# A change to a kernel

A Trainium2 kernel in Tile. Each change is traced through the code before it is run; then its result is given, and at the end why.

## The inputs

From the reference program:

~~~python
kernel_name = 'mk_conv_attn_hybrid_d2_conv_nhwc256_2e4f96'
~~~

The reference program's inputs, by name, type and shape:

~~~text
x: float32 [8, 56, 56, 256]
L0_conv_qkv_w: float32 [768, 256]
L0_conv_qkv_b: float32 [768]
L0_conv_lepe_w: float32 [256, 1, 3, 3]
L0_conv_lepe_b: float32 [256]
L0_conv_out_w: float32 [256, 256]
L0_conv_out_b: float32 [256]
L1_attn_Wq: float32 [256, 256]
L1_attn_bq: float32 [256]
L1_attn_Wk: float32 [256, 256]
L1_attn_bk: float32 [256]
L1_attn_Wv: float32 [256, 256]
L1_attn_bv: float32 [256]
L1_ffn_U_i: float32 [256, 256]
L1_ffn_V_i: float32 [256, 256]
L1_ffn_b_i: float32 [256]
L1_ffn_U_f: float32 [256, 256]
L1_ffn_V_f: float32 [256, 256]
L1_ffn_b_f: float32 [256]
L1_ffn_U_c: float32 [256, 256]
L1_ffn_V_c: float32 [256, 256]
L1_ffn_b_c: float32 [256]
L1_ffn_U_o: float32 [256, 256]
L1_ffn_V_o: float32 [256, 256]
L1_ffn_b_o: float32 [256]
~~~

## The kernel

This version passes the check below.

~~~python
from contextlib import ExitStack
import concourse.bass as bass
import concourse.tile as tile
from concourse import mybir
from concourse._compat import with_exitstack
from concourse.masks import make_identity
F32 = mybir.dt.float32
U32 = mybir.dt.uint32
AF = mybir.ActivationFunctionType
ALU = mybir.AluOpType
AX = mybir.AxisListType
PSUM = bass.MemoryType.PSUM
DRAM = bass.MemoryType.DRAM
SP = mybir.EngineType.SP
P = 128
C = 256
NWIN = 7
R = 8
W = NWIN * R
S = R * R
NREG = NWIN * NWIN
ROW = NWIN * S
N = NREG * S
HD = C // 8
TOPK = 4
KEYS = TOPK * S
ROUNDS = KEYS // 8 // 8
QB = 112
NQB = ROW // QB
NBLK = N // QB
HALO = 3
KB = QB + 2 * HALO
LINES = ROW + 2 * W
LEAD = QB + HALO
TB = 16
XB = 8
SLOTS = 4
PRIORITY = 3000
GATES = 3
J = 4
UJ = C // J
GJ = GATES * UJ
SCALE = 1.0 / 16.0
REPLACED = -3.0e38
MASKED = -1.0e30
def _rsqrt(nc, out, var, eps, mhalf):
    nc.gpsimd.tensor_scalar(out, var, eps, None, ALU.add)
    nc.gpsimd.tensor_tensor(out, out, mhalf, ALU.pow)
def _halve(nc, t, views):
    for v in views:
        for g in (0, 2):
            w = v.rearrange("p (j g u) -> p j g u", g=GATES, u=UJ)[:, :, g, :]
            nc.vector.tensor_scalar(w, w, 0.5, None, ALU.mult)
@with_exitstack
def _layers(ctx: ExitStack, tc, a, out):
    x, xt, xh = a["x"], a["xt"], a["xh"]
    nc = tc.nc
    nb = x.shape[0]
    const = ctx.enter_context(tc.tile_pool(name="const", bufs=1))
    images_p = ctx.enter_context(tc.tile_pool(name="images", bufs=nb))
    rowp = ctx.enter_context(tc.tile_pool(name="row", bufs=2))
    keep = ctx.enter_context(tc.tile_pool(name="keep", bufs=2))
    one = ctx.enter_context(tc.tile_pool(name="one", bufs=1))
    work = ctx.enter_context(tc.tile_pool(name="work", bufs=3))
    two = ctx.enter_context(tc.tile_pool(name="two", bufs=2))
    small = ctx.enter_context(tc.tile_pool(name="small", bufs=6))
    image = ctx.enter_context(tc.tile_pool(name="image", bufs=1))
    rwork = ctx.enter_context(tc.tile_pool(name="r_work", bufs=3))
    dram = ctx.enter_context(tc.tile_pool(name="dram", bufs=1, space=DRAM))
    ps_sc = ctx.enter_context(tc.tile_pool(name="ps_sc", bufs=2, space=PSUM))
    ps_pt = ctx.enter_context(tc.tile_pool(name="ps_pt", bufs=1, space=PSUM))
    ps_av = ctx.enter_context(tc.tile_pool(name="ps_av", bufs=1, space=PSUM))
    ps_mm = ctx.enter_context(tc.tile_pool(name="ps_mm", bufs=2, space=PSUM))
    ps_r = ctx.enter_context(tc.tile_pool(name="ps_r", bufs=1, space=PSUM))
    def bank():
        return ps_mm.tile([P, 512], F32, name="mm")
    ident = const.tile([P, P], F32, name="ident")
    make_identity(nc, ident)
    mhalf = const.tile([P, NQB + 1], F32, name="mhalf")
    nc.vector.memset(mhalf, -0.5)
    grp = const.tile([P, P], F32, name="grp")
    nc.gpsimd.memset(grp, 0.125)
    for mult, base, step in ((1, 0, -8), (-1, 7, 8)):
        nc.gpsimd.affine_select(
            out=grp, in_=grp, compare_op=ALU.is_ge, fill=0.0, base=base,
            pattern=[[step, P // 8], [0, 8]], channel_multiplier=mult,
        )
    mask = const.tile([QB, 3, KB], F32, name="mask")
    nc.gpsimd.memset(mask, 0.0)
    for v in range(3):
        bounds = [(-1, 0, 1), (1, 2 * HALO, -1)]
        if v == 0:
            bounds.append((0, -HALO, 1))
        if v == 2:
            bounds.append((0, KB - HALO - 1, -1))
        for mult, base, step in bounds:
            nc.gpsimd.affine_select(
                out=mask[:, v, :], in_=mask[:, v, :], compare_op=ALU.is_ge, fill=MASKED,
                base=base, pattern=[[step, KB]], channel_multiplier=mult,
            )
    def load(name, shape, src):
        t = const.tile(shape, F32, name=name)
        nc.sync.dma_start(t, src)
        return t
    w0 = load("w0", [P, 2, 3 * C], a["w0t"].rearrange("(k p) o -> p k o", p=P))
    b0 = load("b0", [P, 6], a["b0c"])
    cw = load("cw", [P, 2, 9], a["lepe_w"].rearrange("(k p) t -> p k t", p=P))
    cb = load("cb", [P, 2], a["lepe_b"])
    wo = load("wo", [P, 2, C], a["wot"].rearrange("(k p) o -> p k o", p=P))
    w1 = load("w1", [P, 2, 3 * C], a["w1t"].rearrange("(k p) o -> p k o", p=P))
    b1 = load("b1", [P, 4], a["b1c"])
    wu = load("wu", [P, 2, GATES * C], a["ut"].rearrange("(k p) o -> p k o", p=P))
    bv0 = load("bv0", [QB, C], a["bv0"].to_broadcast((QB, C)))
    bo = load("bo", [QB, C], a["bo"].to_broadcast((QB, C)))
    bv1 = load("bv1", [KB, C], a["bv1"].to_broadcast((KB, C)))
    bu = load("bu", [QB, GATES * C], a["br"].to_broadcast((QB, GATES * C)))
    _halve(nc, wu, [wu[:, k, :] for k in range(2)])
    _halve(nc, bu, [bu])
    diag = const.tile([P, 2, 9, P], F32, name="diag")
    for k in range(2):
        for t in range(9):
            nc.vector.tensor_scalar(diag[:, k, t, :], ident, cw[:, k, t : t + 1], None, ALU.mult)
    def norm_and_route(b, im):
        def chunk(p):
            xc = two.tile([P, 2, ROW], F32, name="xchunk")
            nc.sync.dma_start(
                xc, xt[b, :, p * ROW : (p + 1) * ROW].rearrange("(k q) s -> q k s", k=2)
            )
            return xc
        def stats(p):
            if p == 0:
                im["st"] = image.tile([P, 2, NWIN, 6], F32, name="gst")
                im["pool"] = image.tile([P, 2, NREG], F32, name="pool")
            xc = chunk(p)
            for k in range(2):
                nc.vector.bn_stats(im["st"][:, k, p, :], xc[:, k, :])
            nc.vector.tensor_reduce(
                im["pool"][:, :, p * NWIN : (p + 1) * NWIN],
                xc.rearrange("p k (n s) -> p k n s", s=S), AX.X, ALU.add,
            )
        def groups():
            st = im["st"]
            mv = image.tile([P, 2, 2], F32, name="gmv")
            for k in range(2):
                nc.vector.bn_aggr(mv[:, k, :], st[:, k].rearrange("p j s -> p (j s)"))
            im["gm"] = gm = images_p.tile([P, 2, 2], F32, name="gm")
            pm = bank()
            nc.tensor.matmul(pm[:, 0:2], grp, mv[:, :, 0], start=True, stop=True)
            nc.vector.tensor_copy(gm[:, 0, :], pm[:, 0:2])
            d = image.tile([P, 2], F32, name="gd")
            nc.vector.tensor_tensor(d, mv[:, :, 0], gm[:, 0, :], ALU.subtract)
            nc.vector.tensor_tensor(d, d, d, ALU.mult)
            nc.vector.tensor_tensor(d, d, mv[:, :, 1], ALU.add)
            pv = bank()
            nc.tensor.matmul(pv[:, 0:2], grp, d, start=True, stop=True)
            nc.vector.tensor_copy(gm[:, 1, :], pv[:, 0:2])
            im["rs"] = rs = images_p.tile([P, 2], F32, name="grs")
            _rsqrt(nc, rs, gm[:, 1, :], 1e-5, mhalf[:, 0:2])
        def route():
            pool = im["pool"]
            nc.vector.tensor_scalar(pool, pool, 1.0 / S, None, ALU.mult)
            normalize(im, pool)
            qk = image.tile([P, 4, NREG], F32, name="qkr")
            for m in range(4):
                pr = bank()
                for k in range(2):
                    nc.tensor.matmul(
                        pr[:, :NREG], w0[:, k, m * P : (m + 1) * P], pool[:, k, :],
                        start=(k == 0), stop=(k == 1),
                    )
                nc.scalar.activation(
                    qk[:, m, :], pr[:, :NREG], AF.Identity, bias=b0[:, m : m + 1]
                )
            pa = bank()
            for k in range(2):
                nc.tensor.matmul(
                    pa[:NREG, :NREG], qk[:, k, :], qk[:, 2 + k, :],
                    start=(k == 0), stop=(k == 1),
                )
            ar = image.tile([NREG, NREG], F32, name="ar")
            nc.vector.tensor_copy(ar, pa[:NREG, :NREG])
            top = image.tile([NREG, 8], F32, name="atop")
            im["idx"] = idx = images_p.tile([NREG, 8], U32, name="aidx")
            nc.vector.max(top, ar)
            nc.vector.max_index(idx, top, ar)
            im["kd"] = dram.tile([NREG, P, 2 * S], F32, name=f"kd{b}")
            im["vd"] = dram.tile([N, C], F32, name=f"vd{b}")
        def keys_values(p):
            xn = chunk(p)
            normalize(im, xn)
            ks = two.tile([P, NWIN, 2, S], F32, name="ks")
            for m in range(2):
                pk = bank()
                for k in range(2):
                    nc.tensor.matmul(
                        pk[:, :ROW], w0[:, k, C + m * P : C + (m + 1) * P],
                        xn[:, k, :], start=(k == 0), stop=(k == 1),
                    )
                nc.scalar.activation(
                    ks[:, :, m, :], pk[:, :ROW].rearrange("p (q s) -> p q s", s=S),
                    AF.Identity, bias=b0[:, 2 + m : 3 + m],
                )
            nc.sync.dma_start(
                im["kd"][p * NWIN : (p + 1) * NWIN].rearrange("q p s -> p q s"),
                ks.rearrange("p q k s -> p q (k s)"),
            )
            for i in range(NQB):
                pv = bank()
                for k in range(2):
                    nc.tensor.matmul(
                        pv[:QB, :C], xn[:, k, i * QB : (i + 1) * QB], w0[:, k, 2 * C :],
                        start=(k == 0), stop=(k == 1),
                    )
                vs = two.tile([QB, C], F32, name="vs")
                nc.scalar.copy(vs, pv[:QB, :C])
                nc.gpsimd.tensor_tensor(vs, vs, bv0, ALU.add)
                t0 = p * ROW + i * QB
                nc.sync.dma_start(im["vd"][t0 : t0 + QB], vs)
        return (
            [lambda p=p: stats(p) for p in range(NWIN)]
            + [groups, route]
            + [lambda p=p: keys_values(p) for p in range(NWIN)]
        )
    def normalize(im, t):
        for k in range(2):
            nc.vector.tensor_scalar(
                t[:, k, :], t[:, k, :], im["gm"][:, 0, k : k + 1], im["rs"][:, k : k + 1],
                ALU.subtract, ALU.mult,
            )
    def queries_and_lepe(b, p, im, row):
        def queries():
            row["xn"] = xn = one.tile([P, 2, LINES], F32, name="xn")
            nc.sync.dma_start(xn, xh[b, p].rearrange("(k q) s -> q k s", k=2))
            normalize(im, xn)
            row["q"] = q = rowp.tile([P, 2, ROW], F32, name="q")
            for m in range(2):
                pq = bank()
                for k in range(2):
                    nc.tensor.matmul(
                        pq[:, :ROW], w0[:, k, m * P : (m + 1) * P],
                        xn[:, k, :ROW], start=(k == 0), stop=(k == 1),
                    )
                nc.scalar.activation(
                    q[:, m, :], pq[:, :ROW], AF.Identity, bias=b0[:, m : m + 1]
                )
            row["v"] = v = rowp.tile([P, 2, R + 2, W + 2], F32, name="v")
            nc.gpsimd.memset(v[:, :, :, 0:1], 0.0)
            nc.gpsimd.memset(v[:, :, :, W + 1 :], 0.0)
            if p == 0:
                nc.gpsimd.memset(v[:, :, 0, 1 : W + 1], 0.0)
            if p == NWIN - 1:
                nc.gpsimd.memset(v[:, :, R + 1, 1 : W + 1], 0.0)
            row["sum"] = keep.tile([P, 2, R, W], F32, name="sum")
        def values(m):
            xn, v = row["xn"], row["v"]
            wv = w0[:, :, 2 * C + m * P : 2 * C + (m + 1) * P]
            bv = b0[:, 4 + m : 5 + m]
            pv = bank()
            for k in range(2):
                nc.tensor.matmul(
                    pv[:, :ROW], wv[:, k, :], xn[:, k, :ROW],
                    start=(k == 0), stop=(k == 1),
                )
            nc.scalar.activation(
                v[:, m, 1 : R + 1, 1 : W + 1].rearrange("p r (q s) -> p q r s", s=R),
                pv[:, :ROW].rearrange("p (q r s) -> p q r s", r=R, s=R),
                AF.Identity, bias=bv,
            )
            for near, lo, to in ((p - 1, ROW, 0), (p + 1, ROW + W, R + 1)):
                if not 0 <= near < NWIN:
                    continue
                ph = bank()
                for k in range(2):
                    nc.tensor.matmul(
                        ph[:, :W], wv[:, k, :], xn[:, k, lo : lo + W],
                        start=(k == 0), stop=(k == 1),
                    )
                nc.scalar.activation(v[:, m, to, 1 : W + 1], ph[:, :W], AF.Identity, bias=bv)
        def convolve(m):
            pl = bank()
            for t in range(9):
                nc.tensor.matmul(
                    pl[:, :ROW], diag[:, m, t, :],
                    row["v"][:, m, t // 3 : t // 3 + R, t % 3 : t % 3 + W],
                    start=(t == 0), stop=(t == 8),
                )
            nc.scalar.activation(
                row["sum"][:, m].rearrange("p r w -> p (r w)"), pl[:, :ROW], AF.Identity,
                bias=cb[:, m : m + 1],
            )
        return [
            queries,
            lambda: values(0),
            lambda: values(1),
            lambda: convolve(0),
            lambda: convolve(1),
        ]
    def region(n, qi, im, row):
        _, regs = nc.values_load_multi_w_load_instructions(
            im["idx"][n : n + 1, 0:TOPK], engines=[SP], min_val=0, max_val=NREG - 1,
            skip_runtime_bounds_check_because="max_index returns places in 49 columns",
        )
        kg = work.tile([P, TOPK, 2, S], F32, name="kg")
        vg = work.tile([P, 2, C], F32, name="vg")
        for j, reg in enumerate(regs):
            nc.sync.dma_start(
                kg[:, j].rearrange("p k s -> p (k s)"),
                im["kd"][bass.ds(reg, 1)].rearrange("o p s -> p (o s)"),
            )
            nc.sync.dma_start(
                vg[(j % 2) * S : (j % 2 + 1) * S, j // 2, :], im["vd"][bass.ds(reg * S, S), :]
            )
        av = ps_av.tile([P, 2, S], F32, name="av")
        for g in range(4):
            rows = slice(g * HD, (g + 1) * HD)
            sc = ps_sc.tile([P, KEYS], F32, name="sc")
            for k in range(2):
                nc.tensor.matmul(
                    sc[k * S : (k + 1) * S, :], row["q"][rows, k, qi * S : (qi + 1) * S],
                    kg[rows, :, k, :], start=True, stop=True,
                )
            top = small.tile([P, ROUNDS, 8], F32, name="top")
            left = work.tile([P, KEYS], F32, name="left")
            src = sc
            for r in range(ROUNDS):
                nc.vector.max(top[:, r, :], src)
                nc.vector.match_replace(left, top[:, r, :], src, REPLACED)
                src = left
            nmax = small.tile([P, 1], F32, name="nmax")
            nc.gpsimd.tensor_scalar(nmax, top[:, 0, 0:1], -SCALE, None, ALU.mult)
            pe = work.tile([P, KEYS], F32, name="pe")
            nc.scalar.activation(pe, sc, AF.Exp, bias=nmax, scale=SCALE)
            tot = small.tile([P, 1], F32, name="tot")
            nc.vector.scalar_tensor_tensor(
                pe, left, REPLACED, pe, ALU.is_equal, ALU.mult, accum_out=tot
            )
            inv = small.tile([P, 1], F32, name="inv")
            nc.vector.reciprocal(inv, tot)
            nc.scalar.activation(pe, pe, AF.Copy, scale=inv)
            pt = ps_pt.tile([P, 2, P], F32, name="pt")
            for jj in range(2):
                nc.tensor.transpose(pt[:, jj, :], pe[:, jj * P : (jj + 1) * P], ident)
            pts = work.tile([P, 2, P], F32, name="pts")
            nc.scalar.copy(pts, pt)
            for k in range(2):
                for jj in range(2):
                    nc.tensor.matmul(
                        av[rows, k, :], vg[:, jj, k * P + g * HD : k * P + (g + 1) * HD],
                        pts[:, jj, k * S : (k + 1) * S], start=(jj == 0), stop=(jj == 1),
                    )
        def add():
            cols = slice(qi * R, (qi + 1) * R)
            nc.vector.tensor_tensor(
                row["sum"][:, :, :, cols], av.rearrange("p k (r s) -> p k r s", s=R),
                row["sum"][:, :, :, cols], ALU.add,
            )
        return add
    def layer_norm(i, src, mv, rs):
        xl = two.tile([QB, C], F32, name="xln")
        nc.vector.tensor_scalar(
            xl, src, mv[:, i, 0:1], rs[:, i : i + 1], ALU.subtract, ALU.mult
        )
        pt = bank()
        for k in range(2):
            nc.tensor.transpose(
                pt[:, k * QB : (k + 1) * QB], xl[:, k * P : (k + 1) * P], ident[:QB, :QB]
            )
        return pt[:, : 2 * QB].rearrange("p (k t) -> p k t", t=QB)
    def project(b, p, im, row):
        def begin():
            row["x1"] = x1 = keep.tile([QB, NQB, C], F32, name="x1")
            row["xc"] = keep.tile([P, 2, LEAD + ROW + HALO], F32, name="xc")
            row["st"] = small.tile([QB, NQB, 6], F32, name="st")
            row["mv"] = small.tile([QB, NQB, 2], F32, name="mv")
            nc.sync.dma_start(
                x1, x[b, p * ROW : (p + 1) * ROW, :].rearrange("(i t) c -> t i c", t=QB)
            )
            for i in range(NQB):
                nc.gpsimd.tensor_tensor(x1[:, i, :], x1[:, i, :], bo, ALU.add)
        def block(i):
            x1, st, mv = row["x1"], row["st"], row["mv"]
            po = bank()
            for k in range(2):
                nc.tensor.matmul(
                    po[:QB, :C],
                    row["sum"][:, k].rearrange("p r w -> p (r w)")[:, i * QB : (i + 1) * QB],
                    wo[:, k, :], start=(k == 0), stop=(k == 1),
                )
            nc.vector.tensor_tensor(x1[:, i, :], po[:QB, :C], x1[:, i, :], ALU.add)
            nc.vector.bn_stats(st[:, i, :], x1[:, i, :])
            nc.vector.bn_aggr(mv[:, i, :], st[:, i, :])
        def end():
            x1, xc, mv = row["x1"], row["xc"], row["mv"]
            rs = small.tile([QB, NQB], F32, name="rs")
            _rsqrt(nc, rs, mv[:, :, 1], 1e-5, mhalf[:QB, :NQB])
            for i in range(NQB):
                nc.scalar.copy(
                    xc[:, :, LEAD + i * QB : LEAD + (i + 1) * QB],
                    layer_norm(i, x1[:, i, :], mv, rs),
                )
            if p == 0:
                nc.gpsimd.memset(xc[:, :, LEAD - HALO : LEAD], 0.0)
            else:
                nc.gpsimd.tensor_copy(xc[:, :, :LEAD], im["xl"])
            if p == NWIN - 1:
                nc.gpsimd.memset(xc[:, :, LEAD + ROW :], 0.0)
            else:
                im["xl"] = images_p.tile([P, 2, LEAD], F32, name="xl")
                nc.gpsimd.tensor_copy(im["xl"], xc[:, :, ROW : ROW + LEAD])
        return [begin] + [lambda i=i: block(i) for i in range(NQB)] + [end]
    def window_attention(b, p, im, row):
        lo = 0 if p else 1
        hi = NQB + 1 if p == NWIN - 1 else NQB
        def queries_keys():
            xc = row["xc"]
            c0, c1 = lo * QB, hi * QB + 2 * HALO
            row["q1"] = q1 = one.tile([P, 2, LEAD + ROW], F32, name="q1")
            row["k1"] = k1 = one.tile([P, 2, LEAD + ROW + HALO], F32, name="k1")
            for off, t, a0, a1 in ((0, q1, c0 + HALO, c1 - HALO), (2, k1, c0, c1)):
                for m in range(2):
                    for f in range(a0, a1, 512):
                        g = min(f + 512, a1)
                        pq = bank()
                        for k in range(2):
                            nc.tensor.matmul(
                                pq[:, : g - f], w1[:, k, (off + m) * P : (off + m + 1) * P],
                                xc[:, k, f:g], start=(k == 0), stop=(k == 1),
                            )
                        nc.scalar.activation(
                            t[:, m, f:g], pq[:, : g - f], AF.Identity,
                            bias=b1[:, off + m : off + m + 1],
                        )
            row["t2"] = one.tile([QB, NQB + 1, C], F32, name="t2")
            row["st2"] = small.tile([QB, NQB + 1, 6], F32, name="st2")
            row["mv2"] = small.tile([QB, NQB + 1, 2], F32, name="mv2")
        def block(i):
            xc, to = row["xc"], row["t2"]
            x1 = row["x1"][:, i - 1, :] if i else im["x1l"]
            n = NQB * p + i - 1
            pv = bank()
            for k in range(2):
                nc.tensor.matmul(
                    pv[:KB, :C], xc[:, k, i * QB : i * QB + KB], w1[:, k, 2 * C :],
                    start=(k == 0), stop=(k == 1),
                )
            v1 = two.tile([KB, C], F32, name="v1")
            nc.scalar.copy(v1, pv[:KB, :C])
            nc.gpsimd.tensor_tensor(v1, v1, bv1, ALU.add)
            ps = bank()
            for k in range(2):
                nc.tensor.matmul(
                    ps[:QB, :KB], row["q1"][:, k, HALO + i * QB : HALO + (i + 1) * QB],
                    row["k1"][:, k, i * QB : i * QB + KB], start=(k == 0), stop=(k == 1),
                )
            s1 = two.tile([QB, KB], F32, name="s1")
            nc.vector.scalar_tensor_tensor(
                s1, ps[:QB, :KB], SCALE, mask[:, 0 if n == 0 else 2 if n == NBLK - 1 else 1, :],
                ALU.mult, ALU.add,
            )
            nmax = small.tile([QB, 1], F32, name="nmax1")
            nc.vector.tensor_reduce(nmax, s1, AX.X, ALU.max, negate=True)
            tot = small.tile([QB, 1], F32, name="tot1")
            nc.scalar.activation(s1, s1, AF.Exp, bias=nmax, accum_out=tot)
            inv = small.tile([QB, 1], F32, name="inv1")
            nc.vector.reciprocal(inv, tot)
            pt = bank()
            nc.tensor.transpose(pt[:KB, :QB], s1, ident[:QB, :QB])
            p1 = two.tile([KB, QB], F32, name="p1")
            nc.scalar.copy(p1, pt[:KB, :QB])
            po = bank()
            nc.tensor.matmul(po[:QB, :C], p1, v1, start=True, stop=True)
            nc.vector.scalar_tensor_tensor(
                to[:, i, :], po[:QB, :C], inv, x1, ALU.mult, ALU.add
            )
            nc.vector.bn_stats(row["st2"][:, i, :], to[:, i, :])
            nc.vector.bn_aggr(row["mv2"][:, i, :], row["st2"][:, i, :])
        def begin_gates():
            row["rs2"] = small.tile([QB, NQB + 1], F32, name="rs2")
            _rsqrt(
                nc, row["rs2"][:, lo:hi], row["mv2"][:, lo:hi, 1], 1e-5, mhalf[:QB, lo:hi]
            )
            for i in range(lo, hi):
                n = NQB * p + i - 1
                nc.sync.dma_start(t2[n][:, b, :], row["t2"][:, i, :])
            if p < NWIN - 1:
                im["x1l"] = images_p.tile([QB, C], F32, name="x1l")
                nc.gpsimd.tensor_copy(im["x1l"], row["x1"][:, NQB - 1, :])
        def gates(i):
            xl = two.tile([P, 2, QB], F32, name="xlT")
            nc.scalar.copy(xl, layer_norm(i, row["t2"][:, i, :], row["mv2"], row["rs2"]))
            gs = two.tile([QB, GATES * C], F32, name="gs")
            for f, g in ((0, 2 * C), (2 * C, 3 * C)):
                pg = bank()
                for k in range(2):
                    nc.tensor.matmul(
                        pg[:QB, : g - f], xl[:, k, :], wu[:, k, f:g],
                        start=(k == 0), stop=(k == 1),
                    )
                nc.scalar.copy(gs[:, f:g], pg[:QB, : g - f])
            nc.gpsimd.tensor_tensor(gs, gs, bu, ALU.add)
            nc.sync.dma_start(
                xg[NQB * p + i - 1][:, b].rearrange("j t g -> t j g"),
                gs.rearrange("t (j g) -> t j g", g=GJ),
            )
        return (
            [queries_keys]
            + [lambda i=i: block(i) for i in range(lo, hi)]
            + [begin_gates]
            + [lambda i=i: gates(i) for i in range(lo, hi)]
        )
    t2 = [dram.tile([QB, nb, C], F32, name=f"t2d{n}") for n in range(NBLK)]
    xg = [dram.tile([J, nb, QB, GJ], F32, name=f"xgd{n}") for n in range(NBLK)]
    V = load("r_v", [P, 2, GATES * C], a["vt"].rearrange("k p m -> p k m"))
    _halve(nc, V, [V[:, k, :] for k in range(2)])
    nc.vector.tensor_scalar(V, V, 0.5, None, ALU.mult)
    state = {
        "h": const.tile([P, 2, 1, nb], F32, name="r_h0"),
        "hc": const.tile([P, 2, nb], F32, name="r_hc0"),
    }
    for t in state.values():
        nc.vector.memset(t, 0.0)
    state["h"] = state["h"][:, :, 0, :]
    gins = [const.tile([P, XB, GJ], F32, name=f"r_gin{i}") for i in range(2)]
    for t in gins:
        nc.gpsimd.memset(t, 0.0)
    pics = ps_r.tile([P, SLOTS, 2 * UJ], F32, name="r_pic")
    pos = ps_r.tile([P, SLOTS, UJ], F32, name="r_po")
    for t in (pics, pos):
        t = t.rearrange("p s u -> p (s u)")
        nc.tensor.matmul(
            t, gins[0].rearrange("p t g -> p (t g)")[:, :P], wu[:, 0, : t.shape[1]],
            start=True, stop=True, skip_group_check=True,
        )
    made = {"tokens": 0, "loaded": 0, "pic": 0, "po": 0}
    def load_terms(end):
        while made["loaded"] < min(end, made["tokens"]):
            t = made["loaded"]
            n, lo = divmod(t, QB)
            for j in range(J):
                nc.sync.dma_start(
                    gins[t // XB % 2][32 * j : 32 * j + nb], xg[n][j, :, lo : lo + XB, :]
                )
            made["loaded"] += XB
    def place_terms(end, name):
        to, f, w = {"pic": (pics, 0, 2 * UJ), "po": (pos, 2 * UJ, UJ)}[name]
        while made[name] < min(end, made["loaded"]):
            t = made[name]
            gin, s = gins[t // XB % 2], t % SLOTS
            nc.scalar.copy(to[:, s : s + 2, :], gin[:, t % XB : t % XB + 2, f : f + w])
            made[name] += 2
    def compact(t):
        return t.rearrange("p (c x) -> p c x", x=32)[:, :, :nb]
    def recurrence(blk):
        n, lo = divmod(blk * TB, QB)
        own = {}
        def begin():
            own["res"] = res = rwork.tile([P, C], F32, name="r_res", bufs=2)
            own["hs"] = rwork.tile([P, 2, TB, nb], F32, name="r_hs", bufs=2)
            nc.sync.dma_start(res, t2[n][lo : lo + TB].rearrange("t b g -> (t b) g"))
        def step(t):
            hs, h, hc = own["hs"], state["h"], state["hc"]
            at = blk * TB + t
            load_terms(at // XB * XB + 2 * XB)
            for name in ("pic", "po"):
                place_terms(at + 1, name)
            pic, po = pics[:, at % SLOTS, :], pos[:, at % SLOTS, :]
            for to, f, w in ((pic, 0, 2 * UJ), (po, 2 * UJ, UJ)):
                for k in range(2):
                    for j in range(J):
                        nc.tensor.matmul(
                            to[32 * j : 32 * j + nb, :], h[:, k, :],
                            V[:, k, j * GJ + f : j * GJ + f + w],
                            start=False, stop=(k == 1), skip_group_check=True,
                        )
            place_terms(at + 3, "pic")
            tic = rwork.tile([P, 2 * UJ], F32, name="r_tic")
            nc.vector.transpose(tic, pic)
            ig = rwork.tile([P, 4, nb], F32, name="r_ig")
            nc.scalar.activation(ig, compact(tic), AF.Tanh)
            to_ = rwork.tile([P, UJ], F32, name="r_to")
            nc.vector.transpose(to_, po)
            og = rwork.tile([P, 2, nb], F32, name="r_og")
            nc.scalar.activation(og, compact(to_), AF.Tanh)
            m = rwork.tile([P, 2, nb], F32, name="r_m")
            nc.vector.scalar_tensor_tensor(
                m, ig[:, 0:2, :], 1.0, ig[:, 2:4, :], ALU.add, ALU.mult
            )
            c = rwork.tile([P, 2, nb], F32, name="r_c")
            nc.vector.scalar_tensor_tensor(c, hc, 0.5, m, ALU.mult, ALU.add)
            tch = rwork.tile([P, 2, nb], F32, name="r_tc")
            nc.scalar.activation(tch, c, AF.Tanh, scale=0.5)
            place_terms(at + 3, "po")
            hn = hs[:, :, t, :]
            nc.vector.scalar_tensor_tensor(hn, og, 1.0, tch, ALU.add, ALU.mult)
            state["h"] = hn
            state["hc"] = hc = rwork.tile([P, 2, nb], F32, name="r_hc")
            nc.gpsimd.tensor_tensor(hc, hn, c, ALU.mult)
        def end():
            hs, res = own["hs"], own["res"]
            pt = bank()[:, : 2 * P].rearrange("p (k q) -> p k q", k=2)
            r = res.rearrange("p (j k u) -> p k j u", j=J, k=2)
            for k in range(2):
                nc.tensor.transpose(
                    pt[:, k, :], hs[:, k].rearrange("p t b -> p (t b)"), ident
                )
            for k in range(2):
                nc.vector.scalar_tensor_tensor(
                    r[:, k], pt[:, k, :].rearrange("p (j u) -> p j u", j=J), 0.5, r[:, k],
                    ALU.mult, ALU.add,
                )
            nc.sync.dma_start(
                out[:, blk * TB : (blk + 1) * TB, :].rearrange("b t c -> t b c"), res
            )
        return [begin] + [lambda t=t: step(t) for t in range(TB)] + [end]
    rows = [(b, p) for p in range(NWIN) for b in range(nb)]
    images = [{} for _ in range(nb)]
    state_of = [{} for _ in rows]
    def after(g):
        b, p = rows[g]
        im, row = images[b], state_of[g]
        return project(b, p, im, row) + window_attention(b, p, im, row)
    steps = []
    ready = 0
    def advance(n):
        with tc.high_priority(offset=PRIORITY):
            for s in steps[:n]:
                s()
        del steps[:n]
    norm = norm_and_route(0, images[0])
    for s in norm + queries_and_lepe(0, 0, images[0], state_of[0]):
        s()
    add = None
    for g, (b, p) in enumerate(rows):
        todo = after(g - 1) if g else []
        if p == 0 and b + 1 < nb:
            todo += norm_and_route(b + 1, images[b + 1])
        if g + 1 < len(rows):
            nb_, np_ = rows[g + 1]
            todo += queries_and_lepe(nb_, np_, images[nb_], state_of[g + 1])
        if p and b == 1:
            blocks = (NQB * p - 1) * QB // TB
            for k in range(ready, blocks):
                steps += recurrence(k)
            ready = blocks
            made["tokens"] = (NQB * p - 1) * QB
            rate = -(-len(steps) // (NWIN * nb))
        for qi in range(NWIN):
            done = region(p * NWIN + qi, qi, images[b], state_of[g])
            if add is not None:
                add()
            add = done
            n = -(-len(todo) // (NWIN - qi))
            for s in todo[:n]:
                s()
            todo = todo[n:]
            if steps:
                advance(rate)
    add()
    for s in after(len(rows) - 1):
        s()
    made["tokens"] = N
    for k in range(ready, N // TB):
        steps += recurrence(k)
    advance(len(steps))
def _body(tc, a, out):
    _layers(tc, a, out)
def _layout(i):
    import numpy as np
    i = {k: np.asarray(v) for k, v in i.items()}
    x = i["x"]
    b = x.shape[0]
    regions = x.reshape(b, NWIN, R, NWIN, R, C).transpose(0, 5, 1, 3, 2, 4)
    u, v, bg = (
        np.stack([np.atleast_2d(i[f"L1_ffn_{n}_{g}"]) for g in "ico"], 1) for n in "UVb"
    )
    u, v, bg = (
        w.reshape(-1, GATES, J, UJ).transpose(0, 2, 1, 3).reshape(-1, GATES * C)
        for w in (u, v, bg)
    )
    v = v.reshape(J, 2, 32, GATES * C).transpose(1, 0, 2, 3).reshape(2, P, GATES * C)
    cm = x.transpose(0, 3, 1, 2)
    xh = np.zeros((b, NWIN, C, LINES), np.float32)
    xh[..., :ROW] = regions.reshape(b, C, NWIN, ROW).transpose(0, 2, 1, 3)
    for p in range(NWIN):
        if p:
            xh[:, p, :, ROW : ROW + W] = cm[:, :, p * R - 1, :]
        if p < NWIN - 1:
            xh[:, p, :, ROW + W :] = cm[:, :, (p + 1) * R, :]
    a = {
        "xt": regions.reshape(b, C, N),
        "xh": xh,
        "x": x.reshape(b, N, C),
        "w0t": i["L0_conv_qkv_w"].T,
        "b0c": i["L0_conv_qkv_b"].reshape(6, P).T,
        "bv0": i["L0_conv_qkv_b"][None, 2 * C :],
        "lepe_w": i["L0_conv_lepe_w"].reshape(C, 9),
        "lepe_b": i["L0_conv_lepe_b"].reshape(2, P).T,
        "wot": i["L0_conv_out_w"].T,
        "bo": i["L0_conv_out_b"][None],
        "w1t": np.concatenate([i["L1_attn_W" + n].T for n in "qkv"], 1),
        "b1c": np.concatenate([i["L1_attn_bq"], i["L1_attn_bk"]]).reshape(4, P).T,
        "bv1": i["L1_attn_bv"][None],
        "ut": u,
        "vt": v,
        "br": bg,
    }
    return {k: np.ascontiguousarray(v) for k, v in a.items()}
def kernel(**inputs):
    import concourse.bacc as bacc
    from concourse.bass_utils import run_bass_kernel_spmd
    arrays = _layout(inputs)
    nc = bacc.Bacc("TRN2", target_bir_lowering=False, num_devices=1)
    aps = {
        n: nc.dram_tensor(n, v.shape, mybir.dt.from_np(v.dtype), kind="ExternalInput").ap()
        for n, v in arrays.items()
    }
    out = nc.dram_tensor("out", arrays["x"].shape, F32, kind="ExternalOutput").ap()
    with tile.TileContext(nc) as tc:
        _body(tc, aps, out)
    r = run_bass_kernel_spmd(nc, [arrays], core_ids=[0])
    return r.results[0]["out"].reshape(inputs["x"].shape)
~~~

## The check

Each version is built for the chip and then run in the instruction-level simulator with its race detector on. The run must end, and the outputs must be finite and agree with the reference within bounds. A version can fail by a data race, a semaphore race, a deadlock, NaN or inf, wrong values, a read of memory that it has not written, or a refusal by the build. The simulator fills memory that was never written with NaN and refuses most reads of bytes that still belong to an earlier tile. Tile gives a tile its slot at its first write; tiles of one tag take their slots in the order in which the code first writes them, while other ready work may be reordered; a deadlock over slots is found when the kernel is built. The race detector takes semaphore waits and drains, with what follows from them, as order. Queue order serves between TensorE's matmuls and transposes, except in the row-tile case below; on another engine it does not order a compute instruction's write after an earlier compute instruction's read, whatever the distance. It also counts as data races, when nothing orders them, two engines on one PSUM bank and 32-partition quadrant, reads included; two matmuls from different row tiles of one tiling mode into one bank and quadrant; and two Pool instructions in which different Q7 cores both read or both write the same 16 partitions, the cores being counted from each operand's start partition. A wait on an engine's compute instruction covers its earlier compute instructions. Most reads of SBUF or PSUM bytes last written under another tensor's name are refused, padding included.

## Change 1, to the kernel above

~~~diff
--- before.py
+++ after.py
@@ -572,7 +572,6 @@
                             V[:, k, j * GJ + f : j * GJ + f + w],
                             start=False, stop=(k == 1), skip_group_check=True,
                         )
-            place_terms(at + 3, "pic")
             tic = rwork.tile([P, 2 * UJ], F32, name="r_tic")
             nc.vector.transpose(tic, pic)
             ig = rwork.tile([P, 4, nb], F32, name="r_ig")
@@ -581,6 +580,7 @@
             nc.vector.transpose(to_, po)
             og = rwork.tile([P, 2, nb], F32, name="r_og")
             nc.scalar.activation(og, compact(to_), AF.Tanh)
+            place_terms(at + 3, "pic")
             m = rwork.tile([P, 2, nb], F32, name="r_m")
             nc.vector.scalar_tensor_tensor(
                 m, ig[:, 0:2, :], 1.0, ig[:, 2:4, :], ALU.add, ALU.mult
@@ -663,7 +663,8 @@
         steps += recurrence(k)
     advance(len(steps))
 def _body(tc, a, out):
-    _layers(tc, a, out)
+    with tc.manual_schedule():
+        _layers(tc, a, out)
 def _layout(i):
     import numpy as np
     i = {k: np.asarray(v) for k, v in i.items()}
~~~

### Trace

1. The hunks in order.
   - Hunk 1 removes `place_terms(at + 3, "pic")` from before `tic`. It touches ScalarE copies from `gins` into the PSUM tile `pics`.
   - Hunk 2 puts the same call after the `og` activation, before `m`.
   - Hunk 3 wraps `_layers` in `tc.manual_schedule()`. No shape or pool count changes, but the instruction order of every engine may.

2. Does the moved placement overwrite live terms? At `at`=0, `place_terms(1)` fills t=0,1 in slots 0,1, and the moved call, with end 3, fills t=2,3 in slots 2,3. At `at`=1 the end is 4, so nothing is placed. At `at`=2, end 5 fills t=4,5 in slots 0,1, whose readers were the `tic` transposes of steps 0 and 1. Those readers come earlier in the code. At the last step, `min(end, made["loaded"])` bounds the loop. The slots are sound.

3. Does `gins` still hold the term? At `at`=6, t=8 comes from `gins[1]`; `load_terms(16)` loaded it at step 0. At `at`=8 the loading goes to 24 and rewrites `gins[0]`; t=0..7 were copied by step 4. The move stays within one step and changes none of these numbers. ScalarE may write a PSUM fp32 operand. The accumulation bits come from the opening `start=True` matmuls and are not changed by ScalarE writes, as the Trainium skill's PSUM page states. This closes.

4. What does hunk 3 change? By its name the context keeps the order in which the code issues instructions; its body is not printed. Without it, the scheduler may move ready work ahead of an instruction whose slot is not free. So each tile must find its slot free in code order. The pools with one buffer come first.

5. `one`: `xn` of row g+1 is written in `queries`, after the `values` calls of row g. `q1`, `k1` and `t2` of one row are last read in its own `block` and `gates` steps, before the next row's `queries_keys`. These pass in code order.

6. `keep`, 2 slots: `sum` of g+1 is first written in `convolve`, after `project(g-1)` within the same `todo`. `images`, `nb` slots: the new `xl` is written after the old one of that image is read, and `x1l` likewise. `r_hs`, 2 slots: the previous block's last `h` is read in the first step of the next. These pass too.

7. `ps_av`, `bufs=1`: `region` makes `av = ps_av.tile(...)`, writes it by `nc.tensor.matmul(av[rows, k, :], ...)`, and returns `add`, whose body reads `av`. The loop is:
   `done = region(...)`
   `if add is not None: add()`
   `add = done`
   For g=0, qi=0, region 0 writes av0, and `add` is None. For qi=1, region 1 is issued whole, including the first write of av1, and only then `add()` reads av0.

8. Can av1 take the slot? There is one slot, and av0 holds it until the VectorE `tensor_tensor` of add 0. In code order that read comes after all four head groups of region 1. TensorE reaches the av1 matmul of group 0 and needs add 0.

9. Could VectorE reach add 0 anyway? Ahead of it stand `nc.vector.max(top[:, r, :], src)` and the rest for groups 1, 2 and 3 of region 1. They read `sc` of those groups, whose matmuls stand on TensorE behind the av1 matmul of group 0. The Trainium skill's TensorE page says matmuls start and complete in program order, and its PSUM page calls the VectorE queue strict FIFO. The cycle is av1 matmul → add 0 → group 1 `max` → group 1 `sc` matmul → av1 matmul. It closes at qi=1 of the first row, and again at every later region.

10. Does `high_priority` break it? It wraps only `steps`, which are empty in row 0, and `add` is outside it. In the earlier version the scheduler could issue add 0 while av1 lacked its slot; a fixed order takes that freedom away.

11. Weighing: the moved copies are sound. The fixed order meets a one-slot PSUM tile whose old reader is issued after its new writer. That is certain at the second region if the context keeps code order, and it should show when the kernel is built. The remaining doubt is the unprinted body of `manual_schedule`. The forecast is a deadlock.

Verdict before the run: it deadlocks (chance of passing: 6 in 100).

### Result

The version deadlocked.

~~~text
DeadlockException: Deadlock detected!
Tile xchunk_1016 (needed by I-1017, InstDMACopy from kernel.py::126) is waiting for a slot of tag 'xchunk' (without tag= or offset=, a tile's tag is its name) of pool 'two' (bufs=2); all of that tag's slots are held by xchunk_1006, xchunk_1011.
Tile av_880 (needed by I-908, InstMatmult from kernel.py::347) is waiting for a slot of tag 'av' (without tag= or offset=, a tile's tag is its name) of pool 'ps_av' (bufs=1); all of that tag's slots are held by av_719.
If the tiles on a line above must be live at the same time, raise bufs= for their tag or give some of them another tag.
  line 719, in kernel: with tile.TileContext(nc) as tc:
~~~

## Trying a fix

Steps 7 to 9 found it: av_719 is av0, holding the only slot of `ps_av`, and I-908 is region 1's first av matmul, needing av_880. xchunk_1016 (I-1017), held up by xchunk_1006 and xchunk_1011, likely waits on VectorE readers behind that stall. The earlier `add()` must precede the next `region`.

~~~diff
--- before.py
+++ after.py
@@ -646,8 +646,7 @@
             rate = -(-len(steps) // (NWIN * nb))
         for qi in range(NWIN):
-            done = region(p * NWIN + qi, qi, images[b], state_of[g])
             if add is not None:
                 add()
-            add = done
+            add = region(p * NWIN + qi, qi, images[b], state_of[g])
             n = -(-len(todo) // (NWIN - qi))
             for s in todo[:n]:
~~~

Each `av` is now read by its `add()` before the next `av` is written in code order, so one slot suffices, with no added PSUM; the tiles already fill eight banks. `sum` is written by `convolve` before its first add and read by `project` after its last. The two `xchunk` slots turn over within each chunk. The remaining risk is another slot or ordering fault under `manual_schedule` that the early deadlock hid; a walk through the other pools found none. Chance of passing: 86 in 100.

The patched version passed the check.

The run confirms that calling the pending `add()` before `region` cures the slot cycle; the patched version was not run on a chip. It keeps `manual_schedule` and the moved placement, and gives up issuing the add after the next region's work. "The earlier `add()` must precede the next `region`" is too strong: it is enough that it precede the next first `av` matmul. Calling it right after its own `region` is another place. The `xchunk` reading was not tested alone.

## Why change 1 failed

With one slot per `bufs=1` tag, the first write of the next tile waits for the last reader of the old one. Once the order is held, that reader must not stand behind work that waits for the new write, as add 0 did on VectorE. The check's text gives the slot rule; the held order follows from the name `manual_schedule` and the result, since its body is not printed. In the first kernel the scheduler could likely move the ready `add` ahead of the blocked work.

On a chip. The build stops while the instructions are being ordered, so no program exists and nothing reaches a chip.

The trace in hindsight. The forecast was right, and steps 7 to 9 decided it; the result names the tiles of the first and second region, as forecast. Step 4 read the meaning of `manual_schedule` from its name, and both runs fit an order kept on each engine. Its sentence that each tile must find its slot free in code order is too strict: the message shows I-1017 waiting as well as the earlier I-908, so one engine's wait does not hold up the others, and a cycle such as that of step 9 is needed. Step 10's account of why the earlier version passed is an inference. The trace did not follow the `xchunk` wait, which is gone in the patched version. The moved `place_terms` call, found sound in steps 2 and 3, stands unchanged in the patched version, which passed.

To carry over. When a kernel with deferred closures is put under a fixed schedule, check for each tag, with as many slots as its `bufs`, that the reader which frees a slot does not stand behind work that waits for the write that needs it. Issuing that reader before the write in code order is enough.
